# A change to a kernel

A Trainium2 kernel in raw Bass. Each change is traced through the code before it is run; then its result is given, and at the end why.

## The inputs

From the reference program:

~~~python
kernel_name = 'mk_gnn_preln_d4_gnn_r16_18b6f2'
~~~

The reference program's inputs, by name, type and shape:

~~~text
x: float32 [3125, 128]
src: int32 [100000]
dst: int32 [100000]
edge_attr_16: float32 [100000, 16]
edge_type_8: int32 [100000]
edge_weight: float32 [100000]
L0_gnn_W: float32 [128, 128]
L0_gnn_att_src: float32 [8, 16]
L0_gnn_att_dst: float32 [8, 16]
L0_gnn_bias: float32 [128]
L0_gnn_gamma: float32 [128]
L0_gnn_beta: float32 [128]
L1_gnn_comp1: float32 [8, 8]
L1_gnn_V1: float32 [8, 128, 128]
L1_gnn_bias1: float32 [128]
L1_gnn_comp2: float32 [8, 8]
L1_gnn_V2: float32 [8, 128, 128]
L1_gnn_bias2: float32 [128]
L2_gnn_Wq: float32 [128, 512]
L2_gnn_bq: float32 [512]
L2_gnn_Wk: float32 [128, 512]
L2_gnn_bk: float32 [512]
L2_gnn_Wv: float32 [128, 512]
L2_gnn_bv: float32 [512]
L2_gnn_Wskip: float32 [128, 128]
L2_gnn_bskip: float32 [128]
L2_gnn_Wbeta: float32 [384]
L2_gnn_gn_weight: float32 [128]
L2_gnn_gn_bias: float32 [128]
L2_gnn_gn_mean_scale: float32 [128]
L3_gnn_ee_w1: float32 [16, 128]
L3_gnn_ee_b1: float32 [128]
L3_gnn_ee_g1: float32 [128]
L3_gnn_ee_bb1: float32 [128]
L3_gnn_ee_w2: float32 [128, 128]
L3_gnn_ee_b2: float32 [128]
L3_gnn_mlp_w1: float32 [128, 128]
L3_gnn_mlp_b1: float32 [128]
L3_gnn_mlp_g1: float32 [128]
L3_gnn_mlp_bb1: float32 [128]
L3_gnn_mlp_w2: float32 [128, 128]
L3_gnn_mlp_b2: float32 [128]
L3_gnn_mlp_g2: float32 [128]
L3_gnn_mlp_bb2: float32 [128]
~~~

## The kernel

This version passes the check below. Parts that the changes do not touch are left out, as marked.

~~~python
from contextlib import ExitStack
import concourse.bass as bass
from concourse import mybir
F32 = mybir.dt.float32
I32 = mybir.dt.int32
ALU = mybir.AluOpType
ACT = mybir.ActivationFunctionType
AX_X = mybir.AxisListType.X
P = 128
N = 3125
E = 100000
D = 128
NT = -(-N // P)
NLAST = N - (NT - 1) * P
NP = NT * P
SUPER = 2 * P
ST = -(-E // SUPER)
SS = 416
K = 2 * SS
SETS = K // 8
NQ = 4
JB = 104
assert ST + NT - 1 <= SS and SS == 4 * JB and SETS % NQ == 0
BIG = 1.0e30
# ... lines 25 to 27 left out
NW = NT * D
ARENA = 30720
def build(nc, t, out):
    ctx = ExitStack()
    with ctx:
# ... lines 33 to 35 left out
        def sem(name):
            stage_sems.append(nc.alloc_semaphore(name=name))
            return stage_sems[-1]
        def end_stage():
            nc.clear_and_free_semaphores(stage_sems)
            stage_sems.clear()
            nc.all_engine_barrier()
# ... lines 43 to 46 left out
        HT = sb("HT", [P, NP])
        idx_src = sb("idx_src", [P, K], I32)
        idx_rel = sb("idx_rel", [P, K], I32)
        drel = sb("drel", [P, K])
        wgt = sb("wgt", [P, K])
        pen = sb("pen", [P, K])
        ntile = sb("ntile", [1, SS], I32)
        estep = sb("estep", [1, SS], I32)
        att = sb("att", [P, K * 8])
        ident = sb("ident", [P, P])
        ones = sb("ones", [P, P])
        lastmask = sb("lastmask", [P, P])
        iota_row = sb("iota_row", [P, P])
        pidx = sb("pidx", [P, 1])
        small = sb("small", [P, 192])
        A = sb("arena", [P, ARENA])
        PS = ctx.enter_context(nc.psum_tensor("PS", [P, 4096], F32))
        drel_rows = dram("drel_rows", [SS, SUPER])
        key_rows = dram("key_rows", [SS, SUPER])
        n_rows = dram("n_rows", [4, JB], I32)
        e_rows = dram("e_rows", [4, JB], I32)
        tab0 = dram("tab0", [NP, 136])
# ... lines 69 to 71 left out
        spill0 = dram("spill0", [SETS, P, 8 * 136])
# ... lines 73 to 80 left out
        EW = small[0:17, 0:D]
        def v3(ap, n=D):
            return ap.rearrange("p (t f) -> p t f", f=n)
        def bc_in(ap, n):
            return ap.unsqueeze(len(ap.shape)).to_broadcast(list(ap.shape) + [n])
        def bc_mid(ap, n):
            return ap.unsqueeze(1).to_broadcast([ap.shape[0], n, ap.shape[1]])
        def bcast_load(eng, dst, src):
            return eng.dma_start(dst, src.partition_broadcast(P))
        def load_tiles(eng, row, at, top):
            _, values = nc.values_load_multi_w_load_instructions(row[0:1, bass.ds(at, 4)], engines=[eng], min_val=0, max_val=top,
                skip_runtime_bounds_check_because="stage_setup clamps every tile number to 0..NT - 1 on chip")
            return values
        class Chain:
            def __init__(self, name, eng):
                self.sem, self.n, self.eng = sem(name), 0, eng
            def __call__(self, ins):
                self.n += 1
                ins.then_inc(self.sem, 1)
                self.eng.wait_ge(self.sem, self.n)
# ... lines 101 to 278 left out
                    def _(pe):
                        transpose_tiles(pe, H, s_h, s_t)
# ... lines 281 to 344 left out
        def after(i, q, n=1):
            return i + (q + n) // NQ, (q + n) % NQ, i * NQ + (q + n)
        def stage_scores(name, heads, table, width, node_tab, node_w, spill, aside=None):
# ... lines 348 to 365 left out
            with nc.Block() as block:
                @block.gpsimd
                def _(pool):
                    gather_sets(pool, name, table, idx_src, G, width, idx_now, full,
                                [(read_done, 1), (spilled, 16)])
# ... lines 371 to 401 left out
                    def load_dst(i, q, s):
                        sp.dma_start(DB[q % 2], rows[0:1, bass.ds(s * 1024, 1024)].to_broadcast([P, 1024])
                                     ).then_inc(db_full[q % 2], 16)
# ... lines 405 to 448 left out
                def _(dve):
# ... lines 450 to 456 left out
                    def onehots(i, q, s):
                        dve.wait_ge(db_full[q % 2], i * (8 * NQ) + (16 * (q // 2) + 16))
                        dve.wait_ge(mm_done, s + (1 - 2 + CR))
                        nc.vector.tensor_scalar(MT[q % 2], DB[q % 2], pidx[:, 0:1], None,
                                                ALU.is_equal).then_inc(mt_done, 1)
                    def step(i, q, s, more):
# ... lines 463 to 468 left out
                        if heads == 8:
                            dve.wait_ge(mm_done, s + 1 + CR)
                            p3 = PS[:, (q % 2) * 512:(q % 2) * 512 + 64].rearrange("p (k h) -> p k h", h=8)
                            a3 = t1.rearrange("p (k h) -> p k h", h=8)
# ... lines 473 to 510 left out
        def stage_softmax(name, heads):
            C = P // heads
            L = K * P // C
            XS, KEY, RST, SC = (A[:, i * 6656:i * 6656 + L] for i in range(4))
# ... lines 515 to 517 left out
            pq = A[:, 29216:29218]
            a3 = att[:, 0:K * heads].rearrange("p (k h) -> p k h", h=heads)
# ... lines 520 to 529 left out
            with nc.Block() as block:
# ... lines 531 to 597 left out
                def _(dve):
# ... lines 599 to 614 left out
                    cont, single, link, run = w
# ... lines 616 to 635 left out
        def stage_aggregate(name, acc, chunks, heads=0, spill=None, width=D, table=None, idx=None,
                            edge_w=None):
            W = sum(chunks)
            o = acc[1]
            ACC = A[:, acc[0]:acc[0] + NT * W]
            G = A[:, o:o + NQ * 8 * width]
            o += NQ * 8 * width
            M = [A[:, o + 1024 * i:o + 1024 * (i + 1)] for i in range(2)]
            o += 2048
            Y = [A[:, o + 8 * W * i:o + 8 * W * (i + 1)] for i in range(2)] if heads or edge_w is not None else None
# ... lines 646 to 652 left out
            RG = 4 if len(chunks) == 2 or edge_w is not None else 8
            full = [sem(f"{name}_g{q}") for q in range(NQ)]
            attr_full = [sem(f"{name}_at{q}") for q in range(NQ)]
            m_done, y_done, sum_done, add_done, z_done, r_done = (sem(name + x) for x in
# ... lines 657 to 662 left out
            with nc.Block() as block:
# ... lines 664 to 683 left out
                if heads:
                    @block.gpsimd
                    def _(pool):
                        pool.sem_inc(y_done, CR)
                        with pool.Fori(0, SETS // NQ) as i:
                            for q in range(NQ):
# ... lines 690 to 694 left out
                                p3 = att[:, bass.ds(s * (8 * heads), 8 * heads)].rearrange("p (k h) -> p k h", h=heads)
# ... lines 696 to 710 left out
                    def _(pool):
                        gather_sets(pool, name, table, idx, G, width, idx_now, full,
                                    [(sum_done, 4) if edge_w is None else (r_done, 1)])
# ... lines 714 to 751 left out
                def _(pe):
# ... lines 753 to 763 left out
                    def step(i, q, s, more):
# ... lines 765 to 775 left out
                        for u in range(4):
# ... lines 777 to 786 left out
                            ins.then_inc(sum_done, 1)
# ... lines 788 to 792 left out
                def _(dve):
                    ch = Chain(name + "_c0", dve)
                    ch(dve.memset(ACC, 0.0))
                    if edge_w is not None:
# ... lines 797 to 799 left out
                        dve.sem_inc(s_ones, 1)
                    dve.sem_inc(add_done, CR)
                    def prepare(i, q, s, load=lambda: None):
                        dve.wait_ge(sum_done, s * 4 + (4 - 8 + CR))
                        if heads:
                            nc.vector.tensor_tensor(v3(M[q % 2]), bc_mid(iota_row[:], 8),
                                                    bc_in(drel[:, bass.ds(s * 8, 8)], P), ALU.is_equal
                                                    ).then_inc(m_done, 1)
                        else:
# ... lines 809 to 815 left out
                            ins.then_inc(m_done, 1)
                        tiles = load()
                        return tiles
                    def add_up(q, s, tiles):
                        for u, n in enumerate(tiles):
                            ss = s * 4 + u
                            dve.wait_ge(sum_done, ss + 1 + CR)
                            if heads == 8:
                                dve.wait_ge(add_done, ss * 2 + CR)
                                a = ACC[:, bass.ds(n * W, W)]
# ... lines 826 to 828 left out
                            for v in range(2):
                                dve.wait_ge(add_done, ss * 2 + (v - 1 + CR))
                                lo, hi = ((0, W // 2), (W // 2, W))[v]
                                b = region(q * 4 + u, v if lead == 2 else 0) + (0 if lead == 2 else lo)
                                a = ACC[:, bass.ds(n * W + lo, hi - lo)]
                                nc.vector.tensor_tensor(a, a, PS[:, b:b + hi - lo], ALU.add).then_inc(add_done, 1)
                    def tiles_of(s):
                        return load_tiles(mybir.EngineType.DVE, ntile, s * 4, NT - 1)
                    def step(i, q, s, more):
                        if more:
                            tiles = prepare(*after(i, q), lambda: tiles_of(s))
                        else:
                            tiles = tiles_of(s)
                        add_up(q, s, tiles)
# ... lines 843 to 848 stand in the diff
            M = [att[:, 1024 * i:1024 * (i + 1)] for i in range(RM)]
            src, typ = HT[:, 0:2 * ST].bitcast(I32), HT[:, 2 * ST:4 * ST].bitcast(I32)
            pos = HT[0:1, 2368:2368 + SS].bitcast(I32)
            zeros = A[:, 30208:30720]
            full = [sem(f"{name}_g{q}") for q in range(RG)]
            s_ix, s_rows, s_pos = sem(name + "_ix"), sem(name + "_rows"), sem(name + "_pos")
            m_done, sum_done, s_zero = sem(name + "_m"), sem(name + "_s"), sem(name + "_z")
            with nc.Block() as block:
                @block.sync
                def _(sp):
# ... lines 859 to 861 left out
                    if aside:
                        aside.loads(sp)
                        aside.slots(sp)
                        aside.stores(sp)
                if aside:
                    @block.scalar
                    def _(act):
                        aside.scalar(act)
                @block.gpsimd
                def _(pool):
                    pool.wait_ge(s_rows, 1)
                    for g in range(GROUPS_N):
                        if g >= RG:
                            pool.wait_ge(sum_done, g - RG + 7)
                        for c in range(8 * g, min(8 * g + 8, 2 * ST)):
                            o = (c % (8 * RG)) * D
                            pool.indirect_dma_start(
                                out=G[:, o:o + D], out_offset=None, in_=table,
                                in_offset=bass.IndirectOffsetOnAxis(ap=src[:, c:c + 1], axis=0)
                            ).then_inc(full[g % RG], 16)
                @block.vector
                def _(dve):
# ... lines 884 to 887 left out
                    else:
                        dve.wait_ge(s_ix, 16)
                        dve.sem_inc(s_rows, 1)
                    dve.tensor_scalar(pos, estep[:], 4 * RG - 1, None, ALU.bitwise_and).then_inc(s_pos, 1)
                    dve.memset(zeros, 0.0).then_inc(s_zero, 1)
                    for s in range(SETS):
# ... lines 894 to 896 left out
                        if s >= RM:
                            dve.wait_ge(sum_done, s - RM + 1)
# ... lines 899 to 906 left out
                        ins.then_inc(m_done, 1)
                @block.tensor
                def _(pe):
                    parts = aside.tensor(pe) if aside else {}
                    pe.wait_ge(s_zero, 1)
# ... lines 912 to 914 left out
                    for s in range(SETS):
                        if s in parts:
                            parts[s]()
                        tiles = load_tiles(mybir.EngineType.PE, ntile, s * 4, NT - 1)
# ... lines 919 to 931 left out
        def bn_vector(dve, ch, Z, gamma, beta, v, mean_scale=None, by_group=None):
# ... lines 933 to 951 left out
            for a, b in GROUPS:
                z = v3(Z[:, a * D:b * D])
                dve.tensor_tensor(z, z, bc_mid(beta, b - a), ALU.add).then_inc(by_group, 1)
        def bn_sems(name):
            return tuple(sem(f"{name}_bn{x}") for x in ("z", "cen", "sq", "sum", "var", "std"))
# ... lines 957 to 967 left out
        def stage_gat_table():
            s_w, s_mm, s_ev, s_st, s_tab = sem("g0_w"), sem("g0_mm"), sem("g0_ev"), sem("g0_st"), sem("g0_tab")
            ad = A[:, 0:NT * 8]
# ... lines 971 to 973 left out
            with nc.Block() as block:
                @block.sync
                def _(sp):
                    sp.dma_start(w, t["L0_gnn_W"]).then_inc(s_w, 16)
                    bcast_load(sp, asb, t["L0_gnn_att_src"].rearrange("h c -> (h c)")).then_inc(s_w, 16)
                    bcast_load(sp, adb, t["L0_gnn_att_dst"].rearrange("h c -> (h c)")).then_inc(s_w, 16)
                    sp.wait_ge(s_st, 1)
                    sp.dma_start(tab0.rearrange("(t p) f -> p t f", p=P), tab).then_inc(s_tab, 16)
                    sp.wait_ge(s_tab, 16)
                @block.tensor
                def _(pe):
                    pe.wait_ge(s_w, 48)
                    project_tiles(pe, HT, w, s_mm)
                @block.scalar
                def _(act):
                    for g in range(7):
                        a, b = 4 * g, min(4 * g + 4, NT)
                        act.wait_ge(s_mm, g + 1)
                        nc.scalar.copy(tab[:, a:b, 0:D], v3(PS[:, a * D:b * D])).then_inc(s_ev, 1)
                @block.vector
                def _(dve):
                    ch = Chain("g0_c", dve)
                    dve.wait_ge(s_w, 48)
                    dve.wait_ge(s_ev, 7)
                    ch(dve.tensor_tensor(v3(tmp), tab[:, :, 0:D], bc_mid(adb, NT), ALU.mult))
                    ch(dve.tensor_reduce(ad.rearrange("p (t h) -> p t h", h=8),
                                         tmp.rearrange("p (t h c) -> p t h c", t=NT, c=16), AX_X, ALU.add))
                    ch(dve.tensor_tensor(v3(tmp), tab[:, :, 0:D], bc_mid(asb, NT), ALU.mult))
# ... lines 1002 to 1016 stand in the diff
                    bcast_load(sp, bias, t["L0_gnn_bias"]).then_inc(s_w, 16)
                    bcast_load(sp, gam, t["L0_gnn_gamma"]).then_inc(s_w, 16)
                    bcast_load(sp, bet, t["L0_gnn_beta"]).then_inc(s_w, 16)
                @block.vector
# ... lines 1021 to 1030 stand in the diff
                        z = v3(Z[:, a * D:b * D])
                        dve.tensor_tensor(z, z, bc_mid(bias, b - a), ALU.add).then_inc(bn[0], 1)
                    ch(dve.tensor_tensor(X[:], X[:], H[:], ALU.add))
                    dve.wait_ge(bn[0], len(GROUPS))
                    bn_vector(dve, ch, Z, gam, bet, (mean, var, std, bn))
                    ch(dve.scalar_tensor_tensor(X[:], Z, 0.0, X[:], ALU.max, ALU.add))
                @block.tensor
                def _(pe):
                    bn_tensor(pe, Z, SQ, bn)
                @block.scalar
                def _(act):
                    bn_scalar(act, Z, SQ, var, std, bn)
        def stage_rel_table(name, i, base):
            s_w, s_mm, s_ea, s_ev = (sem(name + x) for x in ("_w", "_mm", "_ea", "_ev"))
            s_out = [sem(f"{name}_o{i}") for i in range(4)]
            wr = A[:, base:base + 1024]
            tb = [A[:, base + 1024 * (i + 1):base + 1024 * (i + 2)] for i in range(4)]
            tab3 = tab_rel.rearrange("(t p r) o -> t p (r o)", p=P, r=R_REL)
            with nc.Block() as block:
# ... lines 1050 to 1059 left out
                def _(dve):
                    for a in range(NT):
                        dve.wait_ge(s_mm, a + 1)
                        if a >= 4:
                            dve.wait_ge(s_out[a % 4], 16 * (a // 4))
                        b = (a % 4) * 1024
                        dve.tensor_copy(tb[a % 4][:, 0:512], PS[:, b:b + 512]).then_inc(s_ev, 1)
                @block.scalar
                def _(act):
                    for a in range(NT):
                        act.wait_ge(s_mm, a + 1)
                        if a >= 4:
                            act.wait_ge(s_out[a % 4], 16 * (a // 4))
                        b = (a % 4) * 1024 + 512
                        nc.scalar.copy(tb[a % 4][:, 512:1024], PS[:, b:b + 512]).then_inc(s_ea, 1)
# ... lines 1075 to 1086 left out
        def stage_rel_end(name, bias_ap):
            s_w, s_h, s_t = sem(name + "_w"), sem(name + "_h"), sem(name + "_t")
            bias = A[:, ARENA - D:ARENA]
            with nc.Block() as block:
                @block.sync
                def _(sp):
                    bcast_load(sp, bias, bias_ap).then_inc(s_w, 16)
                @block.vector
                def _(dve):
                    ch = Chain(name + "_c", dve)
                    dve.wait_ge(s_w, 16)
                    ch(dve.tensor_tensor(v3(H[:]), v3(PS[:, 0:NW]), bc_mid(bias, NT), ALU.add))
                    dve.tensor_scalar(H[:], H[:], 0.0, None, ALU.max).then_inc(s_h, 7)
                @block.tensor
                def _(pe):
                    transpose_tiles(pe, H, s_h, s_t)
                @block.scalar
                def _(act):
                    for g in range(7):
                        a, b = 512 * g, min(512 * g + 512, NP)
                        act.wait_ge(s_t, g + 1)
                        nc.scalar.copy(HT[:, a:b], PS[:, a:b])
        def stage_edge_sum(name, ACC, bias_ap, base):
            s_w, s_b, s_t, s_te, s_mm, s_me, s_o = (
                sem(name + x) for x in ("_w", "_b", "_t", "_te", "_mm", "_me", "_o"))
            a3 = ACC.rearrange("p (t f) -> p t f", f=257)
            FT, S = (A[:, base + NW * i:base + NW * (i + 1)] for i in range(2))
            o = base + 2 * NW
            w2, b2, bias = (A[:, o + D * i:o + D * (i + 1)] for i in range(3))
# ... lines 1116 to 1118 left out
                def _(sp):
                    sp.dma_start(w2, t["L3_gnn_ee_w2"]).then_inc(s_w, 16)
                    bcast_load(sp, b2, t["L3_gnn_ee_b2"]).then_inc(s_w, 16)
                    bcast_load(sp, bias, bias_ap).then_inc(s_w, 16)
                    sp.wait_ge(s_me, 7)
                    sp.dma_start(edge_sum, S).then_inc(s_o, 16)
                    sp.wait_ge(s_o, 16)
# ... lines 1126 to 1147 left out
                def _(act):
                    for g, (lo, hi) in enumerate(GROUPS):
                        act.wait_ge(s_t, g + 1)
                        b = (g % 4) * 512
                        nc.scalar.copy(FT[:, lo * P:hi * P], PS[:, b:b + (hi - lo) * P]).then_inc(s_te, 1)
# ... lines 1153 to 1174 left out
                def _(sp):
                    sp.dma_start(wq, t["L2_gnn_Wq"]).then_inc(s_w, 16)
                    sp.dma_start(wkt, t["wkb_t"]).then_inc(s_w, 16)
                    sp.dma_start(bq, t["bq_t"]).then_inc(s_w, 16)
                    sp.dma_start(tab_x.rearrange("(t p) f -> p t f", p=P), v3(H[:])).then_inc(s_tab, 16)
                    sp.wait_ge(s_tab, 16)
# ... lines 1181 to 1214 left out
                def _(act):
                    for a in range(NT):
                        act.wait_ge(s_u, a + 1)
                        o = 1024 + (a % 2) * 1024
                        nc.scalar.activation(U[:, a * 516:(a + 1) * 516].rearrange("p (c f) -> p c f", c=2),
                                             PS[:, o:o + 1024].rearrange("p (c f) -> p c f", c=2)[:, :, 0:258],
                                             ACT.Copy, scale=float(D) ** -0.5).then_inc(s_ue, 1)
            return U
        def stage_transformer_end(ACC):
# ... lines 1224 to 1235 left out
            rd, ra = A[:, o:o + 100], A[:, o + 100:o + 200]
# ... lines 1237 to 1304 left out
                def _(pool):
                    for c in range(NT):
                        pool.wait_ge(s_tm, 2 * c + 2)
                        sk = SK[:, c * D:(c + 1) * D]
                        nc.gpsimd.tensor_tensor(sk, sk, OUT[:, c * D:(c + 1) * D], ALU.subtract).then_inc(s_pk, 1)
# ... lines 1310 to 1365 left out
        class RelationWeights:
# ... lines 1367 to 1372 left out
            def loads(self, sp):
                for i in range(2):
                    sp.dma_start(self.v[i].rearrange("i (b o) -> i b o", b=R_REL),
                                 t[f"L1_gnn_V{i + 1}"].rearrange("b i o -> i b o")).then_inc(self.s_wl, 16)
                    bcast_load(sp, self.cb[i], t[f"L1_gnn_comp{i + 1}"].rearrange("r b -> (r b)")).then_inc(self.s_wl, 16)
            def stores(self, sp):
                for i in range(2):
                    sp.wait_ge(self.s_wr, i + 1)
                    sp.dma_start(rel_w[i], self.wr[i]).then_inc(self.s_ws, 16)
                sp.wait_ge(self.s_ws, 32)
# ... lines 1383 to 1400 left out
        class EdgeStatistics:
# ... lines 1402 to 1419 left out
            def loads(self, sp):
                sp.dma_start(self.at, t["attr"].rearrange("(p q) f -> p (q f)", p=EP)).then_inc(self.s_ld, 16)
                sp.dma_start(self.w1, t["L3_gnn_ee_w1"]).then_inc(self.s_ld, 16)
                for d, n in ((self.g1, "g1"), (self.bb1, "bb1"), (self.b1, "b1")):
                    sp.dma_start(d, t["L3_gnn_ee_" + n].partition_broadcast(17)).then_inc(self.s_ld, 16)
            def slots(self, sp):
# ... lines 1426 to 1430 left out
            def stores(self, sp):
                sp.wait_ge(self.s_sl, 16 * 4 * SETS)
                sp.wait_ge(self.s_row, 1)
                sp.dma_start(small[16:17, 0:D], self.row).then_inc(self.s_row2, 16)
                sp.wait_ge(self.s_row2, 16)
# ... lines 1436 to 1463 left out
            def vector(self, dve):
                ch = Chain("e_c", dve)
                mean, std, row, cov = self.mean, self.std, self.row, self.cov
                def masks():
# ... lines 1468 to 1478 left out
                def centre():
# ... lines 1480 to 1484 left out
                    a3 = self.at.rearrange("p (q f) -> p q f", f=16)
                    dve.tensor_tensor(a3, a3, bc_mid(mean[0:EP, :], EQ), ALU.subtract).then_inc(self.s_cen, 1)
                def fold():
# ... lines 1488 to 1504 left out
                    dve.tensor_tensor(row, row, self.bb1[0:1, :], ALU.add).then_inc(self.s_row, 1)
                return {2: masks, 8: centre, 16: fold}
        def stage_gin_layer(name, Z, w_ap, vecs, last):
            s_w, s_h, s_t, s_te, s_mm, s_out, s_st = (sem(name + x) for x in ("_w", "_h", "_t", "_te", "_mm", "_out", "_st"))
# ... lines 1509 to 1513 left out
            with nc.Block() as block:
                @block.sync
                def _(sp):
# ... lines 1517 to 1519 left out
                    if last:
                        rows = node_view(out, True)
                        for i, (lo, hi) in enumerate(((0, 12), (12, NT - 1))):
                            sp.wait_ge(s_out, i + 1)
                            sp.dma_start(rows[:, lo:hi, :], v3(Z[:, lo * D:hi * D])).then_inc(s_st, 16)
                        sp.dma_start(node_view(out, False), Z[0:NLAST, (NT - 1) * D:NW]).then_inc(s_st, 16)
                        sp.wait_ge(s_st, 48)
                @block.tensor
                def _(pe):
                    pe.wait_ge(s_w, 64)
                    transpose_tiles(pe, Z, s_h, s_t)
                    project_tiles(pe, HT, w, s_mm, s_te)
                    bn_tensor(pe, Z, SQ, bn)
                @block.scalar
                def _(act):
                    for g in range(7):
                        lo, hi = 512 * g, min(512 * g + 512, NP)
                        act.wait_ge(s_t, g + 1)
                        nc.scalar.copy(HT[:, lo:hi], PS[:, lo:hi]).then_inc(s_te, 1)
                    bn_scalar(act, Z, SQ, var, std, bn)
                @block.vector
                def _(dve):
                    ch = Chain(name + "_c", dve)
                    for lo, hi in GROUPS:
                        if last:
                            dve.sem_inc(s_h, 1)
                        else:
                            c = slice(lo * D, hi * D)
# ... lines 1548 to 1550 left out
                    for g, (lo, hi) in enumerate(GROUPS):
                        dve.wait_ge(s_mm, g + 1)
                        c = slice(lo * D, hi * D)
                        dve.tensor_tensor(v3(Z[:, c]), v3(PS[:, c]), bc_mid(b, hi - lo), ALU.add).then_inc(bn[0], 1)
                    dve.wait_ge(bn[0], len(GROUPS))
                    bn_vector(dve, ch, Z, gam, bet, (mean, var, std, bn))
                    if last:
                        half = 12 * D
                        dve.scalar_tensor_tensor(Z[:, 0:half], Z[:, 0:half], 0.0, X[:, 0:half], ALU.max, ALU.add
                                                 ).then_inc(s_out, 1)
                        dve.scalar_tensor_tensor(Z[:, half:NW], Z[:, half:NW], 0.0, X[:, half:NW], ALU.max, ALU.add
                                                 ).then_inc(s_out, 1)
                    else:
                        ch(dve.tensor_scalar(Z, Z, 0.0, None, ALU.max))
        stage_setup()
        end_stage()
        stage_norm("n0")
# ... lines 1568 to 1580 stand in the diff
        stage_rel_table("r1", 0, 16384)
        end_stage()
        stage_sum("s1", tab_rel, True, aside=EdgeStatistics())
        end_stage()
        stage_rel_end("b1", t["L1_gnn_bias1"])
        end_stage()
        stage_rel_table("r2", 1, 16384)
        end_stage()
        ACC = stage_aggregate("s2", (0, NT * 257), [257], table=tab_rel, idx=idx_rel, edge_w=EW)
        end_stage()
        stage_edge_sum("b2", ACC, t["L1_gnn_bias2"], 8192)
        end_stage()
        stage_norm("n2")
        end_stage()
        U = stage_queries()
        end_stage()
        stage_scores("a2", 4, tab_x, 129, U, 516, spill2)
        end_stage()
        stage_softmax("x2", 4)
        end_stage()
        ACC = stage_aggregate("s3", (0, NT * 516), [258, 258], heads=4, spill=spill2, width=129)
        end_stage()
# ... lines 1603 to 1608 left out
        ACC = A[:, 0:NW]
# ... lines 1610 to 1613 left out
def kernel(x, src, dst, edge_attr_16, edge_type_8, edge_weight, **weights):
# ... lines 1615 to 1620 left out
    def rows(a, fill):
# ... lines 1622 to 1645 left out
~~~

## The check

Each version is built for the chip and then run in the instruction-level simulator with its race detector on. The run must end, and the outputs must be finite and agree with the reference within bounds. A version can fail by a data race, a semaphore race, a deadlock, NaN or inf, wrong values, a read of memory that it has not written, or a refusal by the build. The simulator fills memory that was never written with NaN and refuses most reads of bytes that still belong to an earlier tile.

## Change 1, to the kernel above

~~~diff
--- before.py
+++ after.py
@@ -843,6 +843,314 @@
                     prepare(0, 0, 0)
                     each_set(dve, step)
             return ACC
+        def stage_gat(ad, aside):
+            LAG, RG = 8, 16
+            CH = SETS // 4
+            DEN = 3200
+            B7 = PS[:, 3584:4096]
+            G = A[:, 256:256 + RG * 1088]
+            o = 256 + RG * 1088
+            DB = [A[:, o + 1024 * i:o + 1024 * (i + 1)] for i in range(2)]
+            MT = [A[:, o + 2048 + 1024 * i:o + 3072 + 1024 * i] for i in range(2)]
+            M = [A[:, o + 4096 + 1024 * i:o + 5120 + 1024 * i] for i in range(2)]
+            assert o + 6144 <= 24576
+            Y = [att[:, 1024 * i:1024 * (i + 1)] for i in range(2)]
+            E = [att[:, 2048 + 256 * i:2304 + 256 * i] for i in range(2)]
+            EX = [att[:, 2560 + 256 * i:2816 + 256 * i] for i in range(2)]
+            XS, SC, DX = (att[:, 3072 + 256 * i:3328 + 256 * i] for i in range(3))
+            RST = att[:, 3840:4097]
+            KEY = [att[:, 4104 + 128 * i:4232 + 128 * i] for i in range(2)]
+            FM, LM = att[:, 4360:4488], att[:, 4488:4616]
+            pq, f8 = att[:, 4616:4620], att[:, 4624:4632]
+            e1 = [att[:, 4640 + 64 * i:4704 + 64 * i] for i in range(2)]
+            zeros = att[:, 4768:5280]
+            o = 5280
+            T33, L33, R33 = (att[0:2, o + 136 * i:o + 136 * i + 132] for i in range(3))
+            o += 408
+            F32_, LB, RB, PV, QV = (att[0:2, o + 128 * i:o + 128 * (i + 1)] for i in range(5))
+            o += 640
+            OH, BD = att[0:2, o:o + 128], att[0:2, o + 128:o + 136]
+            mx, dd, fx = (att[0:2, o + 136 + 4 * i:o + 140 + 4 * i] for i in range(3))
+            delta = att[0:2, o + 148:o + 150]
+            r0 = att[0:2, o + 152:o + 152 + CH]
+            assert o + 200 <= 6656
+            kf, kl, cont = (HT[0:2, K * i:K * (i + 1)] for i in range(3))
+            link, back = A[0:2, 28800:28800 + K], A[0:2, 29632:29632 + K]
+            full = [sem(f"f_g{q}") for q in range(RG)]
+            s_db = [sem(f"f_db{q}") for q in range(2)]
+            s_kd = [sem(f"f_kd{q}") for q in range(2)]
+            (mt_done, s_ab, mm_done, read_done, e_done, t1_done, x_done, mask_done, f_done, t2_done, r_done, d_ready,
+             fx_done, pq_ready, t3_done, p_done, d_done, t4_done, ex_done, scale_done, m_done, y_done, sum_done,
+             s_zero, s_row, s_lk) = (sem("f_" + x) for x in (
+                 "mt", "ab", "mm", "rd", "e", "t1", "x", "mask", "f", "t2", "r", "dr", "fx", "pr", "t3", "p", "d", "t4",
+                 "ex", "sc", "m", "y", "sum", "z", "row", "lk"))
+            rows = drel_rows.rearrange("j e -> (j e)").unsqueeze(0)
+            slots = key_rows.rearrange("j (g e) -> (j g) e", g=2)
+            def flag(c):
+                return kf[:, 32 * c:32 * c + 1]
+            def step_of(s):
+                return (s // 4 - 1, s % 4) if 4 <= s < SETS + 4 else (None, None)
+            with nc.Block() as block:
+                @block.sync
+                def _(sp):
+                    def load_dst(s):
+                        sp.dma_start(DB[s % 2], rows[0:1, s * 1024:(s + 1) * 1024].to_broadcast([P, 1024])
+                                     ).then_inc(s_db[s % 2], 16)
+                    def load_key(c):
+                        for h in range(4):
+                            sp.dma_start(KEY[c % 2][32 * h:32 * h + 32, :], slots[32 * c:32 * c + 32, :]
+                                         ).then_inc(s_kd[c % 2], 16)
+                    load_dst(0)
+                    load_dst(1)
+                    sp.dma_start(kf, slots[:, 0:1].rearrange("c o -> o c").to_broadcast([2, K]),
+                                 allow_slow_non_contiguous=True).then_inc(s_row, 16)
+                    sp.dma_start(kl, slots[:, P - 1:P].rearrange("c o -> o c").to_broadcast([2, K]),
+                                 allow_slow_non_contiguous=True).then_inc(s_row, 16)
+                    sp.dma_start(r0, drel_rows.rearrange("(c j) e -> c (j e)", j=16)[:, 0:1].rearrange("c o -> o c")
+                                 .to_broadcast([2, CH]), allow_slow_non_contiguous=True).then_inc(s_row, 16)
+                    load_key(0)
+                    load_key(1)
+                    aside.loads(sp)
+                    for s in range(2, SETS):
+                        sp.wait_ge(mt_done, s - 1)
+                        load_dst(s)
+                        if s % 4 == 3 and 2 <= s // 4 < CH:
+                            sp.wait_ge(d_done, s // 4 - 1)
+                            load_key(s // 4)
+                    aside.stores(sp)
+                @block.gpsimd
+                def _(pool):
+                    for s in range(SETS):
+                        if s >= RG:
+                            pool.wait_ge(y_done, s - RG + 1)
+                        for k in range(8):
+                            o = ((s % RG) * 8 + k) * 136
+                            pool.indirect_dma_start(
+                                out=G[:, o:o + 136], out_offset=None, in_=tab0,
+                                in_offset=bass.IndirectOffsetOnAxis(ap=idx_src[:, 8 * s + k:8 * s + k + 1], axis=0)
+                            ).then_inc(full[s % RG], 16)
+                @block.scalar
+                def _(act):
+                    def onehots(s):
+                        act.wait_ge(s_db[s % 2], 16 * (s // 2 + 1))
+                        if s >= 2:
+                            act.wait_ge(mm_done, s - 1)
+                        nc.scalar.activation(MT[s % 2], DB[s % 2], ACT.Abs, bias=pidx[:, 0:1], scale=-1.0
+                                             ).then_inc(s_ab, 1)
+                        act.wait_ge(s_ab, s + 1)
+                        nc.scalar.activation(MT[s % 2], MT[s % 2], ACT.Relu, bias=ones[:, 0:1], scale=-1.0
+                                             ).then_inc(mt_done, 1)
+                    onehots(0)
+                    for s in range(SETS + 4):
+                        if s + 1 < SETS:
+                            onehots(s + 1)
+                        c, b = step_of(s)
+                        if b == 0:
+                            act.wait_ge(t1_done, c + 1)
+                            if c:
+                                act.wait_ge(d_done, c)
+                            nc.scalar.copy(XS, B7[:, 128:384]).then_inc(x_done, 1)
+                        elif b == 2:
+                            act.wait_ge(d_ready, c + 1)
+                            nc.scalar.activation(fx, dd, ACT.Exp, scale=flag(c)).then_inc(fx_done, 1)
+                        elif b == 3:
+                            act.wait_ge(t4_done, c + 1)
+                            if c >= 2:
+                                act.wait_ge(sum_done, 4 * (c - 1))
+                                act.wait_ge(y_done, 4 * (c - 1))
+                            nc.scalar.activation(EX[c % 2], B7[:, 128:384], ACT.Exp).then_inc(ex_done, 1)
+                @block.vector
+                def _(dve):
+                    ch = Chain("f_c", dve)
+                    relation = aside.vector(dve)
+                    dve.memset(zeros, 0.0).then_inc(s_zero, 1)
+                    def flags():
+                        dve.wait_ge(s_row, 48)
+                        ch(dve.memset(cont[:, 0:1], -BIG))
+                        ch(dve.tensor_tensor(cont[:, 1:K], kf[:, 1:K], kl[:, 0:K - 1], ALU.not_equal))
+                        ch(dve.tensor_scalar(cont[:, 1:K], cont[:, 1:K], -BIG, None, ALU.mult))
+                        ch(dve.tensor_tensor(kl, kf, kl, ALU.not_equal))
+                        ch(dve.tensor_scalar(kl, kl, -BIG, None, ALU.mult))
+                        ch(dve.tensor_tensor(back[:, 0:K - 1], cont[:, 1:K], kl[:, 0:K - 1], ALU.add))
+                        ch(dve.memset(back.rearrange("p (c j) -> p c j", j=32)[:, :, 31:32], -BIG))
+                        ch(dve.tensor_tensor(link, cont, kl, ALU.add))
+                        ch(dve.tensor_scalar(kf, cont, -1.0, None, ALU.is_ge))
+                        dve.memset(RST[:, 0:1], -BIG)
+                        dve.memset(RST[:, 128:129], -BIG)
+                        dve.memset(RST[:, 256:257], -BIG)
+                        dve.memset(T33, -BIG)
+                        dve.memset(R33, -BIG)
+                        dve.memset(L33, -BIG)
+                        dve.memset(QV, -BIG)
+                        ch(dve.tensor_copy(delta, ident[0:2, 0:2]))
+                    def masks(c):
+                        k = KEY[c % 2]
+                        dve.wait_ge(s_kd[c % 2], 64 * (c // 2 + 1))
+                        r = RST[:, 0:256].rearrange("p (g e) -> p g e", g=2)[:, :, 1:P]
+                        ch(dve.tensor_tensor(r, bc_mid(k[:, 1:P], 2), bc_mid(k[:, 0:P - 1], 2), ALU.not_equal))
+                        dve.tensor_scalar(FM, k, k[:, 0:1], -BIG, ALU.not_equal, ALU.mult)
+                        dve.tensor_scalar(LM, k, k[:, P - 1:P], -BIG, ALU.not_equal, ALU.mult)
+                        ch(dve.tensor_scalar(r, r, -BIG, None, ALU.mult))
+                        dve.sem_inc(mask_done, 1)
+                    def scans(c):
+                        dve.wait_ge(x_done, c + 1)
+                        ch(dve.tensor_tensor_scan(SC, RST[:, 0:256], XS, -BIG, ALU.add, ALU.max))
+                        dve.tensor_tensor_scan(SC[:, ::-1], RST[:, 1:257][:, ::-1], SC[:, ::-1], -BIG, ALU.add, ALU.max
+                                               ).then_inc(f_done, 1)
+                    def chain(c):
+                        sl = slice(32 * c, 32 * c + 32)
+                        t3, r3, l3 = (a.rearrange("p (h j) -> p h j", j=33) for a in (T33, R33, L33))
+                        f3, b3, rb3, p3, q3 = (a.rearrange("p (h j) -> p h j", j=32) for a in (F32_, LB, RB, PV, QV))
+                        dve.tensor_copy(t3[:, :, 0:1], r3[:, :, 32:33])
+                        dve.tensor_copy(l3[:, :, 1:33], bc_mid(link[:, sl], 4))
+                        dve.tensor_copy(b3, bc_mid(back[:, sl], 4))
+                        dve.tensor_scalar(OH, iota_row[0:2, :], r0[:, c:c + 1], None, ALU.is_equal)
+                        dve.wait_ge(t2_done, c + 1)
+                        dve.tensor_copy(t3[:, :, 1:33], B7[0:2, 256:384].rearrange("p (h j) -> p h j", j=32))
+                        ch(dve.tensor_copy(F32_, B7[0:2, 128:256]))
+                        dve.sem_inc(r_done, 1)
+                        dve.tensor_tensor_scan(R33, L33, T33, -BIG, ALU.add, ALU.max)
+                        ch(dve.tensor_tensor_scan(RB[:, ::-1], LB[:, ::-1], F32_[:, ::-1], -BIG, ALU.add, ALU.max))
+                        ch(dve.tensor_tensor(p3, r3[:, :, 0:32], bc_mid(cont[:, sl], 4), ALU.add))
+                        dve.tensor_tensor(q3[:, :, 0:31], rb3[:, :, 1:32], bc_mid(cont[:, 32 * c + 1:32 * c + 32], 4),
+                                          ALU.add)
+                        ch(dve.tensor_tensor(mx, rb3[:, :, 0], p3[:, :, 0], ALU.max))
+                        dve.tensor_tensor(dd, t3[:, :, 0], mx, ALU.subtract).then_inc(d_ready, 1)
+                        dve.wait_ge(fx_done, c + 1)
+                        dve.scalar_tensor_tensor(BD.rearrange("p (g h) -> p g h", g=2), bc_mid(fx, 2), -1.0,
+                                                 bc_in(delta, 4), ALU.add, ALU.mult).then_inc(pq_ready, 1)
+                    def maxima(c):
+                        dve.wait_ge(t3_done, c + 1)
+                        dve.tensor_copy(f8, B7[:, 136:144])
+                        ch(dve.tensor_copy(pq, B7[:, 128:132]))
+                        dve.sem_inc(p_done, 1)
+                        g = [SC[:, 128 * i:128 * (i + 1)] for i in range(2)]
+                        dve.scalar_tensor_tensor(g[0], FM, pq[:, 0:1], g[0], ALU.add, ALU.max)
+                        ch(dve.scalar_tensor_tensor(g[1], FM, pq[:, 1:2], g[1], ALU.add, ALU.max))
+                        dve.scalar_tensor_tensor(g[0], LM, pq[:, 2:3], g[0], ALU.add, ALU.max)
+                        ch(dve.scalar_tensor_tensor(g[1], LM, pq[:, 3:4], g[1], ALU.add, ALU.max))
+                        if c:
+                            dve.wait_ge(t4_done, c)
+                        dve.tensor_tensor(DX, XS, SC, ALU.subtract).then_inc(d_done, 1)
+                    def rescale(c):
+                        n = dve.value_load(ntile[0:1, 16 * c:16 * c + 1], min_val=0, max_val=NT - 1)
+                        dve.wait_ge(sum_done, 4 * c)
+                        a = PS[:, bass.ds(n * D, D)].rearrange("p (h c) -> p h c", c=16)
+                        d = PS[:, bass.ds(n * 8 + DEN, 8)]
+                        dve.scalar_tensor_tensor(d, f8, 1.0, d, ALU.add, ALU.mult)
+                        ch(dve.scalar_tensor_tensor(a, bc_in(f8, 16), 1.0, a, ALU.add, ALU.mult))
+                        dve.sem_inc(scale_done, 1)
+                    def weigh(s):
+                        if s >= 2:
+                            dve.wait_ge(sum_done, s - 1)
+                        dve.tensor_tensor(v3(M[s % 2]), bc_mid(iota_row[:], 8), bc_in(drel[:, 8 * s:8 * s + 8], P),
+                                          ALU.is_equal).then_inc(m_done, 1)
+                        c, q = s // 4, s % 4
+                        dve.wait_ge(ex_done, c + 1)
+                        dve.wait_ge(full[s % RG], 128 * (s // RG + 1))
+                        w = EX[c % 2].rearrange("p (h j) -> p j h", j=32)[:, 8 * q:8 * q + 8, :]
+                        g = G[:, (s % RG) * 1088:(s % RG + 1) * 1088].rearrange("p (k f) -> p k f", f=136)
+                        dve.tensor_tensor(Y[s % 2].rearrange("p (k h c) -> p k h c", k=8, h=8),
+                                          g[:, :, 0:D].rearrange("p k (h c) -> p k h c", h=8), bc_in(w, 16), ALU.mult
+                                          ).then_inc(y_done, 1)
+                    def scores(s):
+                        c, q = s // 4, s % 4
+                        if c >= 2:
+                            dve.wait_ge(t1_done, c - 1)
+                        dve.wait_ge(full[s % RG], 128 * (s // RG + 1))
+                        dve.wait_ge(mm_done, s + 1)
+                        g = G[:, (s % RG) * 1088:(s % RG + 1) * 1088].rearrange("p (k f) -> p k f", f=136)
+                        e3 = e1[s % 2].rearrange("p (k h) -> p k h", h=8)
+                        if s >= 2:
+                            dve.wait_ge(e_done, s - 1)
+                        dve.tensor_tensor(e3, B7[:, 0:64].rearrange("p (k h) -> p k h", h=8), g[:, :, D:D + 8], ALU.add
+                                          ).then_inc(read_done, 1)
+                        dve.wait_ge(read_done, s + 1)
+                        dve.scalar_tensor_tensor(
+                            E[c % 2].rearrange("p (h j) -> p j h", j=32)[:, 8 * q:8 * q + 8, :], e3, 0.2, e3,
+                            ALU.mult, ALU.max).then_inc(e_done, 1)
+                    for s in range(SETS + LAG):
+                        if s == 3:
+                            flags()
+                        c, b = step_of(s)
+                        if s >= LAG and s % 4 == 0:
+                            rescale((s - LAG) // 4)
+                        if b is not None:
+                            (masks, scans, chain, maxima)[b](c)
+                        if s >= LAG:
+                            weigh(s - LAG)
+                        if s < SETS:
+                            scores(s)
+                        if s in (20, 40, 60, 80):
+                            relation[s // 20 - 1]()
+                @block.tensor
+                def _(pe):
+                    pe.wait_ge(s_zero, 1)
+                    for b in range(7):
+                        nc.tensor.matmul(PS[:, b * 512:(b + 1) * 512], ident[:], zeros, start=True, stop=True)
+                    def score_products(s):
+                        tiles = load_tiles(mybir.EngineType.PE, ntile, s * 4, NT - 1)
+                        pe.wait_ge(mt_done, s + 1)
+                        c, b = step_of(s - 1)
+                        if b is not None:
+                            pe.wait_ge((x_done, r_done, p_done, ex_done)[b], c + 1)
+                        elif s:
+                            pe.wait_ge(read_done, s)
+                        for k in range(8):
+                            ins = nc.tensor.matmul(B7[:, k * 8:k * 8 + 8], MT[s % 2][:, k * P:(k + 1) * P],
+                                                   ad[:, bass.ds(tiles[k // 2] * 8, 8)], start=True, stop=True)
+                        ins.then_inc(mm_done, 1)
+                    def softmax_step(s):
+                        c, b = step_of(s)
+                        if s < SETS:
+                            pe.wait_ge(read_done, s + 1)
+                        elif b:
+                            pe.wait_ge((x_done, r_done, p_done)[b - 1], c + 1)
+                        if b == 0:
+                            pe.wait_ge(e_done, 4 * c + 4)
+                            for g in range(2):
+                                ins = nc.tensor.transpose(B7[:, 128 + 128 * g:256 + 128 * g],
+                                                          E[c % 2][:, 128 * g:128 * (g + 1)], ident[:])
+                            ins.then_inc(t1_done, 1)
+                        elif b == 1:
+                            pe.wait_ge(f_done, c + 1)
+                            s3 = SC.rearrange("p (g e) -> p g e", g=2)
+                            nc.tensor.transpose(B7[0:2, 128:256], s3[:, :, 0], ident[:])
+                            nc.tensor.transpose(B7[0:2, 256:384], s3[:, :, P - 1], ident[:]).then_inc(t2_done, 1)
+                        elif b == 2:
+                            pe.wait_ge(pq_ready, c + 1)
+                            nc.tensor.transpose(B7[:, 128:130], PV, ident[0:2, 0:2])
+                            nc.tensor.transpose(B7[:, 130:132], QV, ident[0:2, 0:2])
+                            nc.tensor.matmul(B7[:, 136:144], OH, BD, start=True, stop=True).then_inc(t3_done, 1)
+                        else:
+                            pe.wait_ge(d_done, c + 1)
+                            for g in range(2):
+                                ins = nc.tensor.transpose(B7[:, 128 + 128 * g:256 + 128 * g],
+                                                          DX[:, 128 * g:128 * (g + 1)], ident[:])
+                            ins.then_inc(t4_done, 1)
+                    def sums(s, tiles, half):
+                        c, q = s // 4, s % 4
+                        for k in range(4 * half, 4 * half + 4):
+                            n, m = tiles[k // 2], M[s % 2][:, k * P:(k + 1) * P]
+                            w = EX[c % 2].rearrange("p (h j) -> p j h", j=32)[:, 8 * q + k, :]
+                            nc.tensor.matmul(PS[:, bass.ds(n * D, D)], m, Y[s % 2][:, k * P:(k + 1) * P],
+                                             start=False, stop=True, skip_group_check=True)
+                            ins = nc.tensor.matmul(PS[:, bass.ds(n * 8 + DEN, 8)], m, w,
+                                                   start=False, stop=True, skip_group_check=True)
+                        if half:
+                            ins.then_inc(sum_done, 1)
+                    for s in range(SETS + LAG):
+                        if s < SETS:
+                            score_products(s)
+                        if s >= LAG:
+                            tiles = load_tiles(mybir.EngineType.PE, ntile, (s - LAG) * 4, NT - 1)
+                            pe.wait_ge(scale_done, (s - LAG) // 4 + 1)
+                            pe.wait_ge(y_done, s - LAG + 1)
+                            sums(s - LAG, tiles, 0)
+                        if step_of(s)[1] is not None:
+                            softmax_step(s)
+                        if s >= LAG:
+                            sums(s - LAG, tiles, 1)
         def stage_sum(name, table, rel, aside=None):
             RG, RM, GROUPS_N = 16, 4, -(-ST // 4)
             G = A[:, 0:RG * 1024]
@@ -1002,15 +1310,14 @@
                     dve.tensor_reduce(tab[:, :, D:D + 8], tmp.rearrange("p (t h c) -> p t h c", t=NT, c=16), AX_X,
                                       ALU.add).then_inc(s_st, 1)
             return ad
-        def stage_gat_end(ACC):
+        def stage_gat_end():
             s_w = sem("g1_w")
             bn = bn_sems("g1")
-            base = NT * 136
+            base = 0
             Z, SQ = A[:, base:base + NW], A[:, base + NW:base + 2 * NW]
             rd = A[:, base + 2 * NW:base + 2 * NW + NT * 8]
             o = base + 2 * NW + 256
             bias, gam, bet, mean, var, std = (A[:, o + D * i:o + D * (i + 1)] for i in range(6))
-            a3 = ACC.rearrange("p (t f) -> p t f", f=136)
             with nc.Block() as block:
                 @block.sync
                 def _(sp):
@@ -1021,10 +1328,10 @@
                 def _(dve):
                     ch = Chain("g1_c", dve)
                     r3 = rd.rearrange("p (t h) -> p t h", h=8)
-                    ch(dve.tensor_scalar(r3, a3[:, :, D:D + 8], 1e-16, None, ALU.add))
+                    ch(dve.tensor_scalar(rd, PS[:, 3200:3200 + NT * 8], 1e-16, None, ALU.add))
                     ch(dve.reciprocal(rd, rd))
                     ch(dve.tensor_tensor(Z.rearrange("p (t h c) -> p t h c", t=NT, c=16),
-                                         a3[:, :, 0:D].rearrange("p t (h c) -> p t h c", c=16), bc_in(r3, 16),
+                                         PS[:, 0:NW].rearrange("p (t h c) -> p t h c", t=NT, c=16), bc_in(r3, 16),
                                          ALU.mult))
                     dve.wait_ge(s_w, 48)
                     for a, b in GROUPS:
@@ -1568,13 +1875,9 @@
         end_stage()
         ad = stage_gat_table()
         end_stage()
-        stage_scores("a0", 8, tab0, 136, ad, 8, spill0, aside=RelationWeights(24576))
-        end_stage()
-        stage_softmax("x0", 8)
-        end_stage()
-        ACC = stage_aggregate("s0", (0, NT * 136), [136], heads=8, spill=spill0, width=136)
-        end_stage()
-        stage_gat_end(ACC)
+        stage_gat(ad, RelationWeights(24576))
+        end_stage()
+        stage_gat_end()
         end_stage()
         stage_norm("n1")
         end_stage()
~~~

### Trace

1. Hunks in order.
 - Hunk 1 adds `stage_gat`. It uses all eight PSUM banks, `G` in 16 gather slots, `DB`, `MT`, `M` in the arena, the softmax buffers in `att`, flags in `HT[0:2]`, `link`/`back` at A 28800, and about 46 semaphores.
 - Hunk 2 makes `stage_gat_end` take no ACC and sets base 0.
 - Hunk 3 makes it read sums at PS 0:3200 and denominators at PS 3200:3400.
 - Hunk 4 replaces the scores, softmax and aggregate calls with `stage_gat`.

2. Sizes. SETS = 104, CH = 26, NW = 3200. G is 256..17664, DB/MT/M end at 23808, under 24576. In att: RST 3840..4097, KEY 4104..4360, FM/LM to 4616, pq 4616, f8 4624, e1 4640..4768, zeros to 5280, T33/L33/R33 to 5688, the five 128-wide rows to 6328, OH/BD to 6464, r0 6480..6506. Nothing overlaps, and att has 6656 columns. `kf, kl, cont` take HT 0..2496. `link` is 28800..29632 and `back` ends at 30464, under 30720. The extent of RelationWeights is in left-out lines.

3. PSUM sums. Seven 512-column `start=True` matmuls of `zeros` write banks 0..6 and set their bits. Sums use `start=False`. n = 24 gives 3072..3200, and `n * 8 + DEN` reaches 3400, both in bank 6, with no operand crossing a bank. The Trainium skill's PSUM page says Vector writes leave the bits alone, so rescaled values are added to. Bank 7 transposes clear only bank 7's bits.

4. Does rescale collide with sums? `rescale(c)` runs at DVE s = 4c+8 after `sum_done` 4c; PE waits `scale_done` c+1 before sums(4c). For c=0 the zeroing matmuls precede t3 in PE order, and `f8` came from t3. At c=25, s=108, sum_done 100 is sums(99), issued at PE s=107. Ordered both ways.

5. Bank 7 is shared by three engines. Trip s=0: products, mm_done 1, scores(0), read_done 1; products(1) waits read_done 1. Trip s=4: products wait read_done 4, softmax_step waits read_done 5 and e_done 4, and transposes give t1_done 1. ACT copies XS, x_done 1; products(5) waits x_done 1. Step 5: t2, then DVE reads, r_done 1; products(6) waits it. Step 6: t3, p_done 1 before products(7). Step 7: t4, ACT Exp, ex_done 1 before products(8).

6. The tail looks weaker: at s=104, `if s < SETS` is false and `elif b` is false for b=0, and no products exist to wait ex_done 25. Can the t1 transposes overwrite columns ACT is still exponentiating for chunk 24? At s=104 PE first runs `pe.wait_ge(y_done, s - LAG + 1)` = 97. weigh(96) issued only after `dve.wait_ge(ex_done, c + 1)` with c=24, that is 25. So ACT's read is finished, transitively. s=105, 106, 107 wait x_done, r_done, p_done 26. After that bank 7 gets no writes.

7. Deadlock over one period, s=4c+6. The DVE chain waits t2_done (PE s=4c+5), then fx_done. ACT first does onehots(4c+7), needing mm_done 4c+6, which is products(4c+5), already issued. PE products(4c+6) need r_done, given before d_ready. PE sums(4c-2) need weigh(4c-2), which follows the chain on DVE, and the chain needs nothing later from PE. At 4c+7 maxima needs t3, after which p_done frees products; ACT's EX wait sum_done 4(c-1) is sums(4c-5) at PE 4c+3. At 4c+8 rescale needs sums(4c-1), issued right after t4. No cycle.

8. SP: load_dst(s) waits mt_done s-1, so DB has been read. load_key(c) at s=4c+3 waits d_done c-1, the last reader of KEY[c%2]; c=25 is at s=103. Counts 64 per key (4 DMAs), 16 per DB, 48 for three rows: each is the full total with no later DMA in flight on that semaphore. G: slot s waits y_done s-15, after both scores and weigh of set s-16; full counts 128 per turn.

9. Buffer reuse. MT waits mm_done s-1; Relu follows Abs through s_ab. E waits t1_done c-1; e1 waits e_done s-1; M and Y wait sum_done s-1. EX waits sum_done and y_done 4(c-1), exactly through set 4c-5, the last user of that copy. XS waits d_done c, which also protects SC for scans(c). DX waits t4_done c. OH, BD, PV and QV are rewritten only after t3_done of the earlier chunk. Unchained DVE writes are followed by a chained one before their first dependent read, and Vector is strict FIFO.

10. Values. One-hot is relu(1-|pidx-drel|), exact for integers. E has columns h*32+j; its transpose puts slot h*32+j on a partition, matching KEY copied to four blocks. The forward scan resets at e=0 and 128, the backward scan uses RST[1:257], resetting at 128 and 256. kl is read for cont before it is overwritten. `back[:,0:K-1]` leaves column 831, filled by the j=31 memset. T33 column 0 carries R33 column 32; PV reads R33[j], QV reads RB[j+1], and QV column 31 stays -BIG.

11. Could the first chunk give NaN? cont[0] = -BIG, carry -1e30, p[0] = -2e30, dd about -1e30, flag 0, Exp of zero is 1, BD = 0, factor 1. Finite. For a continued node fx = exp(old max - new max), placed on node r0[c] of tile ntile[16c], applied before the chunk's own sums. DX ≤ 0. Masked edges have no one-hot, and a duplicated super does not continue a real node from the previous slot. How setup fills key rows is in left-out lines.

12. Operands. Rescale and Z each have one PSUM input. Weigh has three free dims per operand. PV transpose uses a 2×2 identity and K=2 partitions; the OH×BD matmul gives 128×8 in (g h) order, as `f8` needs. `ACT.Abs` is filler in every table set by the Trainium skill's ScalarE page. The body of `aside.vector` is left out; the calls index 0..3.

13. stage_gat_end: Z 0..3200, SQ to 6400, rd to 6600, vectors from 6656. Both PSUM reads are chained before bn[0] rises, so bn work follows. Nodes without edges give 0 × 1e16 = 0.

14. Weighing: no race, cycle, wrong index or unwritten read emerged. The riskiest access is the s=104 transpose into bank 7, closed by y_done 97 through ex_done 25. Residual doubt lies in left-out aside code and the builder's treatment of `value_load`. A pass is forecast.

Verdict before the run: it passes the check (chance of passing: 81 in 100).

### Result

The version passed the check. It also gave the right result on a Trainium2 chip.

## Why change 1 passed

A near version failed with a data race:

~~~text
RaceCondition: Single-core race (core 0)
WRITE(att) without proper synchronization with prior op READ(att) which is DVE instruction #72, but this WRITE is only synchronized with DVE instructions through #71.
Prior Instruction I-4188 : DVE TensorScalarPtr wait:S[f_rd]>=1 out=[dt.float32@att_set+2048:[[6656, 128], [1, 8], [32, 8]]] in=[dt.float32@att_set+4640:[[6656, 128], [1, 64]], 0.2, dt.float32@att_set+4640:[[6656, 128], [1, 64]]] op0=AluOpType.mult reverse0=False op1=AluOpType.max reverse1=False apply_transpose=False is_tensor_scalar_addr=False is_scalar_tensor_tensor=True is_tensor_tensor_scan=False negate_second_output=False  update:S[f_e]++1
[cut]
~~~

From that version to this one:

~~~diff
--- before.py
+++ after.py
@@ -863,7 +863,7 @@
             FM, LM = att[:, 4360:4488], att[:, 4488:4616]
             pq, f8 = att[:, 4616:4620], att[:, 4624:4632]
-            e1 = att[:, 4640:4704]
-            zeros = att[:, 4704:5216]
-            o = 5216
+            e1 = [att[:, 4640 + 64 * i:4704 + 64 * i] for i in range(2)]
+            zeros = att[:, 4768:5280]
+            o = 5280
             T33, L33, R33 = (att[0:2, o + 136 * i:o + 136 * i + 132] for i in range(3))
             o += 408
@@ -1061,5 +1061,7 @@
                         dve.wait_ge(mm_done, s + 1)
                         g = G[:, (s % RG) * 1088:(s % RG + 1) * 1088].rearrange("p (k f) -> p k f", f=136)
-                        e3 = e1.rearrange("p (k h) -> p k h", h=8)
+                        e3 = e1[s % 2].rearrange("p (k h) -> p k h", h=8)
+                        if s >= 2:
+                            dve.wait_ge(e_done, s - 1)
                         dve.tensor_tensor(e3, B7[:, 0:64].rearrange("p (k h) -> p k h", h=8), g[:, :, D:D + 8], ALU.add
                                           ).then_inc(read_done, 1)
~~~

The place that broke nearby is the small score buffer `e1`. On DVE, `scores(s)` writes it with the add ending in `then_inc(read_done, 1)`. It then reads it in the `scalar_tensor_tensor` ending in `then_inc(e_done, 1)`. `read_done` orders that write before that read, but not that read before the next set's write.

The near version had one `e1` and no wait on `e_done` before the add on DVE. Its message names the set 0 reader: it waits `S[f_rd]>=1`, reads att 4640 and updates `S[f_e]`. The write is not printed; it is likely the add of set 1. That add waits `mm_done` 2, and PE's second product group waits `read_done` 1. So the chain reaches the first add, just before the reader, which matches "only synchronized with DVE instructions through #71".

Now set 1 uses the other half. `dve.wait_ge(e_done, s - 1)` holds set 2 until set 0's reader is done, and set 103 until 102 readers, through set 101, are done.

The rule comes from the message: a later DVE write over an earlier DVE read needs a wait that covers the read, or an explicit drain, between them. The Trainium skill's PSUM page calls the queue strict FIFO, and its VectorE page measures stale same-engine data only for read-after-write. Harm on a chip from this write-after-read is therefore unlikely (not run).

The trace in hindsight. The forecast was right. Step 9 met it with "e1 waits e_done s-1", the wait that the near version lacked; but that wait reaches only set s-2's reader, so it is the two halves that clear set s-1's. Step 6's tail argument also recounts correctly: `y_done` 97 implies weigh(96), which waited `ex_done` 25.

Step 8 is false in "d_done c-1, the last reader of KEY[c%2]". `d_done` comes from the subtraction of `XS` and `SC`; the last reader of that key is the `LM` operation in `masks(c - 2)`, earlier on DVE.

Step 9 is false in "Unchained DVE writes are followed by a chained one before their first dependent read". The `e3` write has no chained instruction before its reader; `dve.wait_ge(read_done, s + 1)` orders them.

Steps 2, 11 and 12 touched left-out lines (the extent of `RelationWeights`, the key rows, `aside.vector`). The pass settles those doubts for the tested inputs, and the `value_load` doubt in step 14.

To carry over. When a scratch buffer is rewritten each trip on one engine, check that a semaphore counted by its last reader or by a later compute instruction on that engine, not only by the write before that reader, is waited on, or that an explicit drain stands, before the next write to the same half.
